# Order of the mask matmuls and the adjacency matmuls inside one attention unit on the tensor engine

A Trainium2 kernel in raw Bass, reviewed for correctness before it was run.

## The reference

~~~python
import numpy as np
import jax
import jax.numpy as jnp
def _softmax(x, axis=-1):
    return jax.nn.softmax(x, axis=axis)
def _gelu(x):
    return jax.nn.gelu(x, approximate=True)
def _silu(x):
    return jax.nn.silu(x)
def _sigmoid(x):
    return jax.nn.sigmoid(x)
def _layernorm(x, axis=-1, eps=1e-05):
    m = jnp.mean(x, axis=axis, keepdims=True)
    v = jnp.var(x, axis=axis, keepdims=True)
    return (x - m) / jnp.sqrt(v + eps)
def _scatter_add(tgt, idx, src, axis=0):
    return tgt.at[idx].add(src)
def _segment_sum(src, seg, n):
    return jax.ops.segment_sum(src, seg, n)
kernel_name = 'mk_adj_ffn_d1_adj_r2_437445'
def setup_inputs(seed: int=0):
    np.random.seed(seed)
    _w = jnp.asarray
    def _rec_inputs():
        import jax
        import jax.numpy as jnp
        _gk = jax.random.key(seed)
        x = -0.0002928 + 1 * jax.random.normal(jax.random.fold_in(_gk, 1), (2048, 512), jnp.float32)
        _a = jax.random.bernoulli(jax.random.fold_in(_gk, 2), 0.0078125, (2048, 2048))
        _af = _a.astype(jnp.float32)
        adj = _af
        return (x, adj)
    x, adj = _rec_inputs()
    def _L0_gnn_setup():
        import jax, jax.numpy as jnp
        import numpy as np
        N = 2048
        D_IN = 512
        H = 16
        DH = D_IN // H
        ALPHA = 0.2
        MASK_VAL = -65500.0
        key = jax.random.key(seed)
        ks = jax.random.split(key, 7)
        x = jax.random.normal(ks[0], (N, D_IN), dtype=jnp.float32)
        adj = jax.random.randint(ks[1], (N, N), 0, 2).astype(jnp.float32)
        s = 1.0 / np.sqrt(D_IN)
        W_seq = jax.random.normal(ks[2], (D_IN, D_IN), dtype=jnp.float32) * s
        a1 = jax.random.normal(ks[3], (DH,), dtype=jnp.float32) / np.sqrt(DH)
        a2 = jax.random.normal(ks[4], (DH,), dtype=jnp.float32) / np.sqrt(DH)
        W_out = jax.random.normal(ks[5], (D_IN, D_IN), dtype=jnp.float32) * s
        b_out = jax.random.normal(ks[6], (D_IN,), dtype=jnp.float32) * 0.01
        return {'x': x, 'adj': adj, 'W_seq': W_seq, 'a1': a1, 'a2': a2, 'W_out': W_out, 'b_out': b_out}
    _L0_gnn_all = _L0_gnn_setup()
    _L0_gnn_in = {k: v for k, v in _L0_gnn_all.items() if k in ('W_seq', 'a1', 'a2', 'W_out', 'b_out')}
    del _L0_gnn_all
    def _L0_ffn_setup():
        import jax, jax.numpy as jnp
        import numpy as np
        DIM = 512
        LATENT = 256
        INTER = 256
        SHARED = 2048
        E = 8
        TOPK = 2
        NGROUP = 2
        TOPKG = 1
        NORM_TOPK = True
        SCALE = 1.0
        B, S = (2, 512)
        def relu2(x):
            r = jnp.maximum(x, 0.0)
            return r * r
        key = jax.random.key(seed)
        ks = jax.random.split(key, 8)
        def w(k, shape, std=0.02):
            return jax.random.normal(k, shape, dtype=jnp.float32) * std
        return {'x': jax.random.normal(ks[0], (B, S, DIM), dtype=jnp.float32), 'gate': w(ks[1], (E, DIM)), 'corr_bias': jnp.zeros((E,), jnp.float32), 'w1': w(ks[2], (E, INTER, LATENT)), 'w2': w(ks[3], (E, LATENT, INTER)), 'fc1_w': w(ks[4], (LATENT, DIM)), 'fc2_w': w(ks[5], (DIM, LATENT)), 'up_w': w(ks[6], (SHARED, DIM)), 'down_w': w(ks[7], (DIM, SHARED))}
    _L0_ffn_all = _L0_ffn_setup()
    _L0_ffn_in = {k: v for k, v in _L0_ffn_all.items() if k in ('gate', 'corr_bias', 'w1', 'w2', 'fc1_w', 'fc2_w', 'up_w', 'down_w')}
    del _L0_ffn_all
    return {'x': x, 'adj': adj, 'L0_gnn_W_seq': _L0_gnn_in['W_seq'], 'L0_gnn_a1': _L0_gnn_in['a1'], 'L0_gnn_a2': _L0_gnn_in['a2'], 'L0_gnn_W_out': _L0_gnn_in['W_out'], 'L0_gnn_b_out': _L0_gnn_in['b_out'], 'L0_ffn_gate': _L0_ffn_in['gate'], 'L0_ffn_corr_bias': _L0_ffn_in['corr_bias'], 'L0_ffn_w1': _L0_ffn_in['w1'], 'L0_ffn_w2': _L0_ffn_in['w2'], 'L0_ffn_fc1_w': _L0_ffn_in['fc1_w'], 'L0_ffn_fc2_w': _L0_ffn_in['fc2_w'], 'L0_ffn_up_w': _L0_ffn_in['up_w'], 'L0_ffn_down_w': _L0_ffn_in['down_w']}
def reference(x, adj, L0_gnn_W_seq, L0_gnn_a1, L0_gnn_a2, L0_gnn_W_out, L0_gnn_b_out, L0_ffn_gate, L0_ffn_corr_bias, L0_ffn_w1, L0_ffn_w2, L0_ffn_fc1_w, L0_ffn_fc2_w, L0_ffn_up_w, L0_ffn_down_w):
    import jax
    import jax.numpy as jnp
    def _L0_gnn_ref(x, adj, W_seq, a1, a2, W_out, b_out):
        import jax, jax.numpy as jnp
        import numpy as np
        N = 2048
        D_IN = 512
        H = 16
        DH = D_IN // H
        ALPHA = 0.2
        MASK_VAL = -65500.0
        seq = (x @ W_seq).reshape(N, H, DH)
        score1 = jnp.einsum('nhd,d->hn', seq, a1)
        score2 = jnp.einsum('nhd,d->hn', seq, a2)
        scores = score1[:, :, None] + score2[:, None, :]
        scores = jax.nn.leaky_relu(scores, negative_slope=ALPHA)
        scores = scores + (1.0 - adj)[None, :, :] * MASK_VAL
        attn = jax.nn.softmax(scores, axis=-1)
        hidden = jnp.einsum('hij,jhd->ihd', attn, seq).reshape(N, D_IN)
        hidden = hidden @ W_out + b_out
        return jax.nn.elu(hidden)
    def _L0_ffn_ref(x, gate, corr_bias, w1, w2, fc1_w, fc2_w, up_w, down_w):
        import jax, jax.numpy as jnp
        import numpy as np
        DIM = 512
        LATENT = 256
        INTER = 256
        SHARED = 2048
        E = 8
        TOPK = 2
        NGROUP = 2
        TOPKG = 1
        NORM_TOPK = True
        SCALE = 1.0
        B, S = (2, 512)
        def relu2(x):
            r = jnp.maximum(x, 0.0)
            return r * r
        Bv, Sv, D = x.shape
        xf = x.reshape(-1, D)
        N = xf.shape[0]
        scores = jax.nn.sigmoid(xf.astype(jnp.float32) @ gate.T)
        sfc = scores + corr_bias
        gs = E // NGROUP
        if NGROUP > 1:
            group_scores = jax.lax.top_k(sfc.reshape(N, NGROUP, gs), 2)[0].sum(-1)
            gidx = jax.lax.top_k(group_scores, TOPKG)[1]
            gmask = jnp.zeros((N, NGROUP), sfc.dtype).at[jnp.arange(N)[:, None], gidx].set(1.0)
            smask = jnp.repeat(gmask, gs, axis=1)
            sfc = jnp.where(smask > 0, sfc, 0.0)
        sel = jax.lax.top_k(sfc, TOPK)[1]
        top_scores = jnp.take_along_axis(scores, sel, axis=1)
        if NORM_TOPK:
            top_scores = top_scores / (top_scores.sum(-1, keepdims=True) + 1e-20)
        flat = sel.reshape(-1)
        perm = jnp.argsort(flat, stable=True)
        sorted_eid = flat[perm]
        scores_sorted = top_scores.reshape(-1)[perm]
        tok = perm // TOPK
        lat = xf @ fc1_w.T
        xs = lat[tok]
        out = jnp.zeros_like(xs)
        for e in range(E):
            he = relu2(xs @ w1[e].T) @ w2[e].T
            out = jnp.where((sorted_eid == e)[:, None], he, out)
        out = out * scores_sorted[:, None]
        comb = jnp.zeros((N, LATENT), out.dtype).at[tok].add(out)
        routed = comb @ fc2_w.T * SCALE
        shared = relu2(xf @ up_w.T) @ down_w.T
        return (routed + shared).reshape(Bv, Sv, D)
    x = x + _L0_gnn_ref(_layernorm(x, axis=-1), adj, L0_gnn_W_seq, L0_gnn_a1, L0_gnn_a2, L0_gnn_W_out, L0_gnn_b_out)
    x = x + _L0_ffn_ref(_layernorm(x, axis=-1)[None], L0_ffn_gate, L0_ffn_corr_bias, L0_ffn_w1, L0_ffn_w2, L0_ffn_fc1_w, L0_ffn_fc2_w, L0_ffn_up_w, L0_ffn_down_w)[0]
    return x
_drawn_inputs = setup_inputs
def setup_inputs(seed=0):
    import zlib
    import numpy as np
    out = dict(_drawn_inputs(seed))
    spreads = {'L0_ffn_corr_bias': (0.0, 0.8)}
    factors = {'L0_gnn_b_out': 6.335,
     'L0_ffn_gate': 8.0,
     'L0_ffn_w1': 8.0,
     'L0_ffn_w2': 8.0,
     'L0_ffn_fc1_w': 8.0,
     'L0_ffn_fc2_w': 8.0,
     'L0_ffn_up_w': 8.0,
     'L0_ffn_down_w': 8.0}
    for name, (base, spread) in spreads.items():
        noise = np.random.default_rng([zlib.crc32(name.encode()), seed]).standard_normal(out[name].shape)
        drawn = base * np.exp(spread * noise) if base else spread * noise
        out[name] = jnp.asarray(drawn.astype(out[name].dtype))
    for name, factor in factors.items():
        out[name] = (out[name] * factor).astype(out[name].dtype)
    return out
~~~

## The kernel before

This version passed the check below.

Parts that the change does not touch are left out, as marked.

~~~python
from contextlib import ExitStack
import concourse.bass as bass
from concourse import mybir
f32 = mybir.dt.float32
f16 = mybir.dt.float16
f8 = mybir.dt.float8e4
f32r = mybir.dt.float32r
u8 = mybir.dt.uint8
u32 = mybir.dt.uint32
i32 = mybir.dt.int32
ALU = mybir.AluOpType
ACT = mybir.ActivationFunctionType
AX = mybir.AxisListType
P = 128
N = 2048
D = 512
H = 16
DH = D // H
T = N // P
KD = D // P
W1 = DH + 1
WD = 2 * W1
WV = 2 * WD
IC = 1024
IT = IC // P
NIC = N // IC
MB = 4
AG = 4
UNITS = H * NIC
DVE_J = 6
E, LAT, INTER, SH = 8, 256, 256, 2048
TC = 512
NC_ = N // TC
TT = TC // P
KL, KI, FS = LAT // P, INTER // P, SH // P
STEPS = NC_ * FS
TILES = (2 * N + E * (P - 1)) // P
EARLY, LAGX = 12, 3
EPS = 1e-5
ALPHA = 0.2
STEEP = 2.0 ** 60
ONE8, MINUS8 = 56, 128
T_A = 12
VTOP = 2.0 ** 15
def build(nc, x, adjT, w_seqT, a_cols, a_mask, w_out, b_out, gateT, corr, w1T, w2T, fc1T, fc2T, upT, downT,
          ident_in, lower_in, tri_in, iota_in, out):
    s1_dram = nc.dram_tensor("s1_rows", (H, N), f32, kind="Internal").ap()
    x1_dram = nc.dram_tensor("x1_rows", (N, D), f32, kind="Internal").ap()
    xs_dram = nc.dram_tensor("sorted_latent_rows", (TILES * P, LAT), f32, kind="Internal").ap()
    y_dram = nc.dram_tensor("sorted_expert_rows", (TILES * P, LAT), f32, kind="Internal").ap()
    ctx = ExitStack()
    with ctx:
        def sem(name):
            return ctx.enter_context(nc.semaphore(name))
        bank = [ctx.enter_context(nc.psum_tensor(f"bank{i}", [P, 512], f32)) for i in range(8)]
# ... lines 56 to 58 left out
        WORDS = (nc.sbuf_usable_end - SB0) // 4
        O_ARENA = T * H * W1
        hid_t = place("hid", 0, [O_ARENA])
        arena = place("arena", O_ARENA, [WORDS - O_ARENA])
        def at(off, words, dt=f32):
            v = arena[:, off - O_ARENA:off - O_ARENA + words]
            return v if dt == f32 else v.bitcast(dt)
        O_ADJ, O_V, O_M, O_VS, O_VT, O_S1B, O_SUM = O_ARENA, 16640, 24832, 41216, 43328, 44384, 46432
        O_SMALL = O_SUM + 4 * IT * WD
# ... lines 68 to 131 left out
        O_SMALL_END = top[0]
# ... lines 133 to 149 left out
        X_BANK = [bank[0], bank[1], bank[5]]
        SEQ_BANK = [bank[2], bank[3]]
        WA_BANK = bank[7]
        ST_BANK = [bank[4], bank[7]]
        ROW_BANK = [bank[4], bank[5], bank[0], bank[1]]
        DEG_BANK = [bank[6], bank[7]]
        TOP_BANK = bank[6]
        X_GROUPS = ((0, 2), (2, 4), (4, 8), (8, 12), (12, 16))
# ... lines 158 to 518 left out
        BROWS, BLOW = 64, 32
# ... lines 520 to 552 left out
        def normalise(pool, t):
            pool.wait_ge(rden_ready, 1 if t < IT else 2)
            if t == 2:
                pool.wait_ge(wo_low, 1)
# ... lines 557 to 582 left out
        PAIRS = H // 2
# ... lines 584 to 588 left out
        GROUPS = [(0, 3), (3, 3), (6, 2)]
        GROUP_OF = [(g, i - GROUPS[g][0]) for i in range(IT) for g in [min(i // 3, 2)]]
        with nc.Block() as block:
# ... lines 592 to 659 left out
                compare_rows(0, DVE_J + 8, T)
                copy_v(12)
                nc.scalar.copy(bias_now[:, 1, :], step_bias[:, 1, :]).then_inc(bias_copied, 1)
                act.wait_ge(bias_copied, 2)
                act.wait_ge(s1_staged[1], 16)
                compare_rows(1, DVE_J, DVE_J + 2)
                copy_v(13)
                split_first(0, slice(0, T_A))
                compare_rows(1, DVE_J + 2, DVE_J + 3)
                copy_v(14)
                compare_rows(1, DVE_J + 3, DVE_J + 5)
                copy_v(15)
                compare_rows(1, DVE_J + 5, DVE_J + 6)
                split_first(1, slice(T_A, T))
                compare_rows(1, DVE_J + 6, T)
                split_high(0, 1)
                compare(0, 2)
                compare(0, 3)
                with act.Fori(0, PAIRS - 1) as p:
                    body(p, False)
                act.wait_ge(wo_loaded, 16)
                act.wait_ge(c2_loaded, 48)
                act.wait_ge(lo_ready, H + 1)
                act.wait_ge(unit_in_psum, UNITS - 2)
                nc.scalar.copy(wo_parts[:, 0, :, :], wo_sb)
                nc.scalar.copy(bout_high[0:BROWS, :], bout_sb[0:BROWS, :]).then_inc(wo_high, 1)
                act.wait_ge(wo_low, 1)
                copy_h(act, 0)
                copy_h(act, 1)
            @block.vector
            def _(dve):
                apply_empty_rows = setup_dve(dve)
                def compare(p, k):
                    dve.wait_ge(s1_staged[k % 2], 32 * p + 16 * (k // 2 + 1))
                    for j in range(DVE_J):
                        last = nc.vector.tensor_scalar(mu8[:, k, j, :], s1b[:, k % 2, :],
                                                       neg_s2[:, 2 * p + k % 2, j:j + 1], float(ONE8), ALU.is_gt, ALU.mult)
                    last.then_inc(dve_compared, 1)
                def mask_own(p, k):
                    cols = slice((k // 2) * IC // 4, (k // 2 + 1) * IC // 4)
                    dve.wait_ge(dve_compared, 4 * p + k + 1)
                    nc.vector.tensor_tensor(mw[:, k, 0:DVE_J, :], mw[:, k, 0:DVE_J, :], adjw[:, 0:DVE_J, cols],
                                            ALU.bitwise_and).then_inc(own_masked, 1)
                def mask_acts(p, k):
                    cols = slice((k // 2) * IC // 4, (k // 2 + 1) * IC // 4)
                    dve.wait_ge(act_compared, 4 * p + k + 1)
                    dve.wait_ge(own_masked, 4 * p + k + 1)
                    nc.vector.tensor_tensor(mw[:, k, DVE_J:, :], mw[:, k, DVE_J:, :], adjw[:, DVE_J:, cols],
                                            ALU.bitwise_and).then_inc(m_ready, 1)
                def collect(p, k):
                    dve.wait_ge(sums_free, 4 * p + k + 1)
                    for g, (t0, n) in enumerate(GROUPS):
                        last = nc.vector.reduce_sum(
                            sums[:, k % 2, t0:t0 + n, :],
                            bank[3 * (k % 2) + g][:, 0:n * WV].rearrange("p (t s c) -> p t c s", t=n, s=2), AX.X)
                    last.then_inc(sums_ready, 1)
                def low_values(p, b):
                    dve.wait_ge(hi_copied, 2 * p + b + 2)
                    nc.vector.tensor_tensor(vs[:, b, :, WD:], vtmp, vs[:, b, :, 0:WD], ALU.subtract).then_inc(lo_ready, 1)
                def low_first(part, tiles):
                    dve.wait_ge(hi_copied, part + 1)
                    nc.vector.tensor_tensor(vs[:, 0, tiles, WD:], vtmp[:, tiles, :], vs[:, 0, tiles, 0:WD],
                                            ALU.subtract).then_inc(lo_ready, 1)
                def products_first(tiles):
                    n = tiles.stop - tiles.start
                    dve.wait_ge(v_copied, T)
                    for c, val in enumerate((bval, nval)):
                        nc.vector.tensor_tensor(vtmp[:, tiles, c * W1:c * W1 + DH], v_sb[:, tiles, 0:DH],
                                                val[:, tiles, 0:1].to_broadcast([P, n, DH]), ALU.mult)
                        last = nc.vector.tensor_copy(vtmp[:, tiles, c * W1 + DH:(c + 1) * W1], val[:, tiles, 0:1])
                    last.then_inc(prod_ready, 1)
                def split_low():
                    dve.wait_ge(wo_high, 1)
                    nc.vector.tensor_tensor(wo_parts[:, 1, :, :], wo_sb, wo_parts[:, 0, :, :].bitcast(f32), ALU.subtract)
                    steps[0] += 1
                    nc.vector.memset(bout_parts.bitcast(f32), 0.0).then_inc(dve_step, 1)
                    dve.wait_ge(dve_step, steps[0])
                    nc.vector.tensor_copy(bout_parts[0:1, :], bout_high[0:1, :].bitcast(f32))
                    nc.vector.tensor_tensor(bout_parts[BLOW:BLOW + 1, :], bout_sb[BLOW:BLOW + 1, :],
                                            bout_high[BLOW:BLOW + 1, :].bitcast(f32), ALU.subtract)
                    nc.vector.tensor_scalar(ones_r, ident2, 0.0, 1.0, ALU.mult, ALU.add).then_inc(wo_low, 1)
                def body(p, last=False, first=False):
                    for k in range(4):
                        if last and k == 2:
                            dve.wait_ge(sums_free, UNITS)
                            nc.vector.reciprocal(rden[:, 0:IT, :], hid[:, 0:IT, :, DH]).then_inc(rden_ready, 1)
                            split_low()
                        if last and k == 3:
                            low_of_h(dve, 0)
                            low_of_h(dve, 1)
                        if k or not first:
                            dve.wait_ge(unit_in_psum, 4 * p + k + 1)
                            collect(p, k)
                        if not last:
                            if k >= 2:
                                low_values(p + 1, k % 2)
                            compare(p + 1, k)
                            mask_own(p + 1, k)
                        if k == 0:
                            mask_acts(p, 3)
                        elif not last:
                            mask_acts(p + 1, k - 1)
                dve.sem_inc(sums_ready, 2)
                dve.wait_ge(seq_in_psum, 8)
                compare(0, 0)
                mask_own(0, 0)
                compare(0, 1)
                mask_own(0, 1)
                mask_acts(0, 0)
                low_first(0, slice(0, T_A))
                products_first(slice(T_A, T))
                low_first(1, slice(T_A, T))
                compare(0, 2)
                mask_acts(0, 1)
                apply_empty_rows((2,))
                low_values(0, 1)
                apply_empty_rows((3,))
                mask_own(0, 2)
                dve.wait_ge(unit_in_psum, 1)
                collect(0, 0)
                mask_acts(0, 2)
                compare(0, 3)
                mask_own(0, 3)
                body(0, first=True)
                with dve.Fori(1, PAIRS - 1) as p:
                    body(p)
                body(PAIRS - 1, last=True)
            @block.gpsimd
            def _(pool):
                setup_pool(pool)
                def products(p, b, tiles=slice(0, T)):
                    h = 2 * p + b
                    vh = v_sb.rearrange("p t (h d) -> p t h d", h=H)[:, :, h, :]
                    n = tiles.stop - tiles.start
                    for c, val in enumerate((bval, nval)):
                        nc.gpsimd.tensor_tensor(vtmp[:, tiles, c * W1:c * W1 + DH], vh[:, tiles, :],
                                                val[:, tiles, bass.ds(h, 1)].to_broadcast([P, n, DH]), ALU.mult)
                        last = nc.gpsimd.tensor_copy(vtmp[:, tiles, c * W1 + DH:(c + 1) * W1], val[:, tiles, bass.ds(h, 1)])
                    last.then_inc(prod_ready, 1)
                def combine(p, k):
                    h = 2 * p + k % 2
                    tiles = slice((k // 2) * IT, (k // 2 + 1) * IT)
                    pool.wait_ge(sums_ready, 4 * p + k + 3)
                    for c in range(2):
                        last = nc.gpsimd.tensor_tensor(
                            scaled[:, k % 2, :, c * W1:(c + 1) * W1], sums[:, k % 2, :, c * W1:(c + 1) * W1],
                            coef[:, h, tiles, c:c + 1].to_broadcast([P, IT, W1]), ALU.mult)
                    last.then_inc(scaled_step, 1)
                    pool.wait_ge(scaled_step, 4 * p + k + 1)
                    nc.gpsimd.tensor_tensor(hid[:, tiles, h, :], scaled[:, k % 2, :, 0:W1],
                                            scaled[:, k % 2, :, W1:], ALU.add).then_inc(sums_free, 1)
                def body(p, first):
                    for k in range(4):
                        pool.wait_ge(dve_compared, 4 * p + k + 4)
                        if k or not first:
                            combine(p - (k == 0), (k - 1) % 4)
                        if k % 2 == 0:
                            pool.wait_ge(lo_ready, 2 * (p + 1) + k // 2 + 1)
                            products(p + 1, k // 2)
                pool.sem_inc(sums_free, 2)
                pool.wait_ge(bn_ready, 1)
                pool.wait_ge(v_copied, T_A)
                products(0, 0, slice(0, T_A))
                pool.wait_ge(v_copied, T)
                pool.wait_ge(lo_ready, 2)
                products(0, 1)
                body(0, True)
                with pool.Fori(1, PAIRS - 1) as p:
                    body(p, False)
                combine(PAIRS - 2, 3)
                combine(PAIRS - 1, 0)
                combine(PAIRS - 1, 1)
                normalise(pool, 0)
                normalise(pool, 1)
                combine(PAIRS - 1, 2)
                normalise(pool, 2)
                combine(PAIRS - 1, 3)
            @block.tensor
            def _(pe):
                setup_pe(pe)
                for p in range(PAIRS):
                    for k in range(4):
                        b = k % 2
                        if p == 0 and k == 0:
                            pe.wait_ge(lo_ready, 1)
                        elif k < 2:
                            pe.wait_ge(lo_ready, 2 * p + b + 2)
                        if p == PAIRS - 1 and k == 3:
                            pe.wait_ge(c2_loaded, 48)
                            transpose_h(pe, 0)
                            transpose_h(pe, 1)
                        pe.wait_ge(sums_ready, 4 * p + k + 1)
                        pe.wait_ge(m_ready, 4 * p + k + 1)
                        def products(i, tokens):
                            g, slot = GROUP_OF[i]
                            o = bank[3 * (k % 2) + g][:, slot * WV:(slot + 1) * WV]
                            od = o.rearrange("p (s c) -> p s c", s=2)[:, :, W1:WD]
                            for j in tokens:
                                last = nc.tensor.matmul(o, m8[:, k, j, i * P:(i + 1) * P], vs[:, b, j, :],
                                                        start=(j == 0), stop=(j == T - 1))
                                for ja in (tokens if j == tokens[0] else ()):
                                    nc.tensor.matmul(
                                        od, adj8[:, ja, (k // 2) * IC + i * P:(k // 2) * IC + (i + 1) * P],
                                        vs[:, b, ja, :].rearrange("p (s c) -> p s c", s=2)[:, :, W1:WD],
                                        start=False, stop=False, skip_group_check=True)
                            return last
                        ahead = [t0 for t0, n in GROUPS] if p == 0 and k == 0 else []
                        for i in ahead:
                            if i == ahead[-1]:
                                pe.wait_ge(v_copied, T - 1)
                            products(i, range(T_A))
                        if ahead:
                            pe.wait_ge(lo_ready, 2)
                        for i in ahead:
                            products(i, range(T_A, T))
                        for i in range(IT):
                            if i not in ahead:
                                last = products(i, range(T))
                        last.then_inc(unit_in_psum, 1)
                pe.wait_ge(wo_low, 1)
                pe.wait_ge(sums_ready, UNITS + 1)
                project_tile(pe, 0)
        def project_sync(sp):
            def store(t):
                sp.wait_ge(x1_ready, t + 1)
                sp.dma_start(x1_dram[t * P:(t + 1) * P, :], x1[:, t, :]).then_inc(
                    x1_stored if t < EARLY else x1_stored_late, 16)
            sp.wait_ge(zero_filled, 16)
            sp.dma_start(ident3, ident_in[:, :]).then_inc(late_consts, 16)
            sp.dma_start(tri, tri_in[:, :]).then_inc(late_consts, 16)
            sp.dma_start(corr_sb, corr[None, :].to_broadcast([P, E])).then_inc(late_consts, 16)
            sp.dma_start(lower_sb.rearrange("p e f -> p (e f)"), lower_in[None, :].to_broadcast([P, E * E])
                         ).then_inc(late_consts, 16)
            sp.dma_start(iota, iota_in[None, :].to_broadcast([P, TILES])).then_inc(late_consts, 16)
            for t in range(2, T):
                store(t - 2)
                sp.dma_start(xr[:, t % 2, :], x[t * P:(t + 1) * P, :]).then_inc(xr_loaded[t % 2], 16)
            sp.wait_ge(x1_stored, 16 * EARLY)
            sp.wait_ge(xn2_ready, EARLY)
            sp.dma_start(fc1_sb, fc1T.rearrange("(k p) l -> p k l", p=P)).then_inc(fc1_loaded, 16)
            for t in range(T - 2, T):
                store(t)
            sp.wait_ge(y_in_psum, T)
            sp.dma_start(acc_first, x1_dram[0:TC, :].rearrange("(t p) d -> p t d", p=P)).then_inc(x1_loaded[0], 16)
            sp.wait_ge(x1_stored_late, 16 * (T - EARLY))
        def project_act(act):
            half = FS // 2
            def elu_parts(t):
                act.wait_ge(y_in_psum, t + 1)
                if t >= 2:
                    act.wait_ge(x1_ready, t - 1)
                nc.scalar.activation(neg[:, t % 2, :], bank[2 + t % 2][:, :], ACT.Relu, scale=-1.0).then_inc(neg_step, 1)
                nc.scalar.activation(pos[:, t % 2, :], bank[2 + t % 2][:, :], ACT.Relu).then_inc(pos_ready, 1)
                act.wait_ge(neg_step, t + 1)
                nc.scalar.activation(neg[:, t % 2, :], neg[:, t % 2, :], ACT.Exp, scale=-1.0).then_inc(e_ready, 1)
            def norm(t):
                act.wait_ge(std2_ready, 3 * t + 3)
                if t >= 2:
                    act.wait_ge(xt2_in_psum, t - 1)
                nc.scalar.activation(xn2[:, t % 2, :], x1[:, t, :], ACT.Identity, bias=std2[:, t:t + 1],
                                     scale=rstd2[:, t:t + 1]).then_inc(xn2_ready, 1)
            def high_of_xt(t):
                act.wait_ge(xt2_in_psum, t + 1)
                nc.scalar.copy(xt[t // TT][:, 0, :, (t % TT) * P:(t % TT + 1) * P],
                               bank[4 + t % 2][:, :].rearrange("p (k n) -> p k n", k=KD)).then_inc(xth_copied, 1)
            for t in range(T):
                if 2 <= t + 1 < T:
                    copy_h(act, t + 1)
                elu_parts(t)
                if t == T - 2:
                    act.wait_ge(up_loaded, 16 * KD)
                    act.wait_ge(x1_stored, 16 * EARLY)
                    act.wait_ge(xn2_ready, EARLY)
                    high_a(act, 0)
                    high_a(act, 1)
                if t in (2, 4, 6, 8):
                    k = t // 2 - 1
                    act.dma_start(up_sb[:, k, :], upT[k * P:(k + 1) * P, :]).then_inc(up_loaded, 16)
                if t == 10:
                    act.dma_start(down_sb[:, 0:half, :], downT[0:half * P, :].rearrange("(f p) n -> p f n", p=P)
                                  ).then_inc(down_loaded[0], 16)
                if t >= LAGX:
                    high_of_xt(t - LAGX)
                if t >= 2:
                    norm(t - 2)
            act.dma_start(down_sb[:, half:, :], downT[half * P:, :].rearrange("(f p) n -> p f n", p=P)).then_inc(down_loaded[1], 16)
            norm(T - 2)
            relu(act, 0)
            high_of_xt(T - 3)
            norm(T - 1)
            high_a(act, 2)
            high_b(act, 0)
            relu(act, 1)
            high_h(act, 0)
            high_of_xt(T - 2)
            high_a(act, 3)
            high_b(act, 1)
            act.wait_ge(fc1_loaded, 16)
            act.wait_ge(x1_stored_late, 16 * (T - EARLY))
            act.wait_ge(xn2_ready, T)
            nc.scalar.copy(fcg[:, :, 0:LAT], fc1_sb)
            nc.scalar.copy(fcg[:, :, LAT:LAT + E], gate_sb).then_inc(fcg_high, 1)
            relu(act, 2)
            high_h(act, 1)
            high_of_xt(T - 1)
            high_a(act, 4)
            high_b(act, 2)
        def project_pool(pool):
            nc.gpsimd.memset(minus_one, -1.0)
            nc.gpsimd.memset(minus_half, -0.5).then_inc(ones_ready, 1)
            pool.wait_ge(ones_ready, 2)
            def root(t):
                pool.wait_ge(var2_ready, t + 1)
                nc.gpsimd.tensor_tensor(rstd2[:, t:t + 1], std2[:, t:t + 1], minus_half, ALU.pow).then_inc(std2_ready, 1)
                pool.wait_ge(std2_ready, 3 * t + 1)
                nc.gpsimd.tensor_tensor(std2[:, t:t + 1], mv2[:, t, 0:1], rstd2[:, t:t + 1], ALU.mult).then_inc(std2_ready, 1)
                pool.wait_ge(std2_ready, 3 * t + 2)
                nc.gpsimd.tensor_tensor(std2[:, t:t + 1], std2[:, t:t + 1], minus_one, ALU.mult).then_inc(std2_ready, 1)
            for t in range(T + 3):
                if t == 3:
                    normalise(pool, 3)
                if 3 <= t < T - 1:
                    normalise(pool, t + 1)
                if t >= 3:
                    root(t - 3)
        def project_dve(dve, step):
            nc.vector.reciprocal(rden[:, IT:, :], hid[:, IT:, :, DH]).then_inc(rden_ready, 1)
            def residual(t):
                dve.wait_ge(xr_loaded[t % 2], 16 * (t // 2 + 1))
                dve.wait_ge(pos_ready, t + 1)
                dve.wait_ge(hn_ready, t + 1)
                step(nc.vector.scalar_tensor_tensor(out=x1[:, t, :], in0=xr[:, t % 2, :], scalar=-1.0,
                                                    in1=pos[:, t % 2, :], op0=ALU.add, op1=ALU.add))
                dve.wait_ge(e_ready, t + 1)
                nc.vector.tensor_tensor(x1[:, t, :], x1[:, t, :], neg[:, t % 2, :], ALU.add).then_inc(x1_ready, 1)
                dve.wait_ge(x1_ready, t + 1)
                step(nc.vector.bn_stats(stat62[:, t % 2, :], x1[:, t, :]))
                step(nc.vector.bn_aggr(mv2[:, t, :], stat62[:, t % 2, :]))
                nc.vector.tensor_scalar(std2[:, t:t + 1], mv2[:, t, 1:2], EPS, None, ALU.add).then_inc(var2_ready, 1)
            def low_of_xt(t):
                dve.wait_ge(xth_copied, t + 1)
                cols = slice((t % TT) * P, (t % TT + 1) * P)
                nc.vector.tensor_tensor(xt[t // TT][:, 1, :, cols], bank[4 + t % 2][:, :].rearrange("p (k n) -> p k n", k=KD),
                                        xt[t // TT][:, 0, :, cols].bitcast(f32), ALU.subtract).then_inc(xtl_ready, 1)
            for t in range(T):
                if 2 <= t + 1 < T:
                    low_of_h(dve, t + 1)
                if t == T - 1:
                    low_a(dve, 0)
                    low_a(dve, 1)
                if t >= 1:
                    residual(t - 1)
                if t >= LAGX + 1:
                    low_of_xt(t - LAGX - 1)
            residual(T - 1)
            low_of_xt(T - 4)
            low_a(dve, 2)
            square(dve, 0)
            low_of_xt(T - 3)
            low_b(dve, 0)
            square(dve, 1)
            low_h(dve, 0)
            low_of_xt(T - 2)
            low_a(dve, 3)
            low_b(dve, 1)
            dve.wait_ge(fcg_high, 1)
            nc.vector.tensor_tensor(fcg[:, :, LAT + E:LAT + 2 * E], gate_sb, fcg[:, :, LAT:LAT + E].bitcast(f32), ALU.subtract)
            nc.vector.tensor_tensor(fcg[:, :, LAT + 2 * E:], fc1_sb, fcg[:, :, 0:LAT].bitcast(f32),
                                    ALU.subtract).then_inc(fcg_ready, 1)
            square(dve, 2)
            low_h(dve, 1)
            low_of_xt(T - 1)
            low_a(dve, 4)
            low_b(dve, 2)
        def project_pe(pe):
            def transpose_x(t):
                pe.wait_ge(xn2_ready, t + 1)
                if t >= 2:
                    pe.wait_ge(xtl_ready, t - 1)
                for k in range(KD):
                    last = nc.tensor.transpose(bank[4 + t % 2][:, k * P:(k + 1) * P], xn2[:, t % 2, k * P:(k + 1) * P], ident2)
                last.then_inc(xt2_in_psum, 1)
            for t in range(T):
                if 2 <= t + 1 < T:
                    transpose_h(pe, t + 1)
                if t:
                    project_tile(pe, t)
                if t >= LAGX:
                    transpose_x(t - LAGX)
            up(pe, 0)
            transpose_x(T - 3)
            up(pe, 1)
            transpose_x(T - 2)
            up(pe, 2)
            transpose_x(T - 1)
        def spread(a, n):
            return a.rearrange("p (t o) -> p t o", o=1).to_broadcast([P, T, n])
        fc1_sb = place("fc1_sb", 0, [KD, LAT])
        sa = place("up_parts", 1024, [2, 2, KD, P], f32r)
        sb_ = place("down_parts", 3072, [2, 2, D], f32r)
        relu_sb = place("relu_sb", 5120, [2, TC])
        FCG = 2 * LAT + 2 * E
# ... lines 1062 to 1087 left out
        ORDER = (0, 1, 4, 5, 6, 7, 2, 3)
# ... lines 1089 to 1102 left out
        FINAL = (12, 13, 14, 15, 0, 1, 2, 3, 4, 5, 6, 7, 8, 9, 10, 11)
# ... lines 1104 to 1127 left out
        TERMS = ((0, 0), (0, 1), (1, 0))
# ... lines 1129 to 1178 left out
        with nc.Block() as block:
# ... lines 1180 to 1344 left out
            def _(dve):
# ... lines 1346 to 1350 left out
                def evict(c, tiles=range(TT)):
                    dve.wait_ge(x1_loaded[c % 2], 16 * (c // 2 + 1))
                    for t in tiles:
                        if t < TT - 1:
                            dve.wait_ge(ob_full, (TT - 1) * c + t + 1)
                        else:
                            dve.wait_ge(down_done, FS * (c + 1))
                        tt(accs[c][:, t, :], ob[t][:, :], accs[c][:, t, :], ALU.add).then_inc(acc_done, 1)
# ... lines 1359 to 1562 left out
            def _(pe):
                def latent(t):
                    pe.wait_ge(fcg_ready, 1)
                    if t < 2:
                        pe.wait_ge(xtl_ready, T - 1 + t)
                    else:
                        pe.wait_ge(lat_copied, t - 1)
                    b, cols = bank[4 + t % 2], slice((t % TT) * P, (t % TT + 1) * P)
# ... lines 1571 to 1619 left out
                def expert_up(j):
                    pe.wait_ge(xsT_ready, j + 1)
                    if j >= 2:
                        pe.wait_ge(eh_ready, j - 1)
                    else:
                        pe.wait_ge(acc_done, 2 * TT + j + 1)
                    product(UB[j % 2], xsT[:, j % 2], epair, expert_of[j], 0).then_inc(eup_in_psum, 1)
# ... lines 1627 to 1633 left out
                def expert_down(i):
                    pe.wait_ge(ehT_ready, i + 1)
                    if i >= 2:
                        pe.wait_ge(ey_ready, i - 1)
                    else:
                        pe.wait_ge(acc_done, 2 * TT + i + 3)
                    product(VB[i % 2], ehT[:, i % 2], epair, expert_of[i], 1).then_inc(ey_in_psum, 1)
# ... lines 1641 to 1649 left out
                def fc2(f):
# ... lines 1651 to 1654 left out
                    if u >= 1:
                        pe.wait_ge(fin_done, u)
                    o = ob[t - (T - TT)] if u < 0 else bank[5]
                    for n, (k, a, b) in enumerate([(k, a, b) for k in range(KL) for a, b in TERMS]):
                        last = nc.tensor.matmul(o[:, :], combT[:, j % 2, a, i, k, :], fc2_parts[:, b, k, :],
# ... lines 1660 to 1699 left out
_INS = ["x", "adjT", "w_seqT", "a_cols", "a_mask", "w_out", "b_out", "gateT", "corr", "w1T", "w2T", "fc1T", "fc2T", "upT",
        "downT", "ident", "lower", "tri", "iota"]
def kernel(**inputs):
# ... lines 1703 to 1706 left out
    data = {
# ... lines 1708 to 1710 left out
        "a_cols": np.stack([np.tile(g["L0_gnn_a1"], P // DH), np.tile(g["L0_gnn_a2"], P // DH)], axis=1),
# ... lines 1712 to 1729 left out
    for name in _INS:
        a = np.ascontiguousarray(data[name])
        arrays[f"in_{name}"] = a
        args.append(nc.dram_tensor(f"in_{name}", a.shape, mybir.dt.from_np(a.dtype), kind="ExternalInput").ap())
    args.append(nc.dram_tensor("out_0", (N, D), f32, kind="ExternalOutput").ap())
# ... lines 1735 to 1738 left out
~~~

## The change

Each attention unit builds, for eight row tiles, a 132-column product of the steepness mask with the split values, and adds a 66-column product of the adjacency with part of the same values. The change issues the two products for one token tile next to each other, instead of running all adjacency products right after the first mask product. Both now read `vs[:, b, j, :]` back to back, and short and long matmuls alternate so that weight loads can hide behind the streaming. The set of products and the accumulated sum stay the same.

~~~diff
--- before.py
+++ after.py
@@ -856,9 +856,9 @@
                             od = o.rearrange("p (s c) -> p s c", s=2)[:, :, W1:WD]
                             for j in tokens:
                                 last = nc.tensor.matmul(o, m8[:, k, j, i * P:(i + 1) * P], vs[:, b, j, :],
                                                         start=(j == 0), stop=(j == T - 1))
-                                for ja in (tokens if j == tokens[0] else ()):
+                                for ja in (j,):
                                     nc.tensor.matmul(
                                         od, adj8[:, ja, (k // 2) * IC + i * P:(k // 2) * IC + (i + 1) * P],
                                         vs[:, b, ja, :].rearrange("p (s c) -> p s c", s=2)[:, :, W1:WD],
                                         start=False, stop=False, skip_group_check=True)
~~~

## The check

The check is the build for the chip, then a run in the instruction-level simulator with its race detector on. The run must end, and the outputs must be finite and agree with the reference within bounds. The ways it can end:

A. it passes
B. a data race: two accesses to the same memory (SBUF, PSUM or DRAM) that nothing orders, a PSUM bank conflict among them
C. a semaphore race: a wait that different increments can meet, or an increment or clear that is not ordered with a wait and can change what the wait sees
D. deadlock or hang: instructions wait on each other for ever, whether the build finds the cycle, the simulator stops, or the run times out
E. NaN or inf turns up in an output or on the way
F. wrong values: finite, but they differ from the reference by more than the check allows
G. a read of memory that was never written or still holds another tile's data, or an access out of bounds
H. the build refuses the kernel: no space, an operand or instruction that the hardware rules do not allow, or a check of the builder such as low-precision accumulation
I. the chip stops the program with an error

## The review, before the run

**What moves.** Only the PE order inside `products(i, tokens)` changes. Before, a call issued main(j0), then every adjacency matmul of the range, then the remaining main matmuls. Now it issues main(j), adj(j) for each j. A call over all tokens therefore ends main(15), adj(15), where it used to end with main(15).

**Completion signal (least trust).** `last` is assigned only by the main matmul: `last = nc.tensor.matmul(o, ...)`. The adjacency call's result is dropped. The unit then signals `last.then_inc(unit_in_psum, 1)`, where `last` is main(15) of i = 7. Tile 7 is never in `ahead` = [0, 3, 6], so this holds for all 32 units.

Previously nothing of the unit followed that instruction. Now adj(15) of i = 7 is issued after it. PE completes in order, so the increment covers everything up to main(15) and not the adjacency matmul behind it.

**Reader of the bank.** DVE runs `dve.wait_ge(unit_in_psum, 1)` and then `collect(0, 0)`. For `GROUPS[2] = (6, 2)` it reads `bank[2][:, 0:264]`. The uncovered matmul writes slot 1 of that bank, which starts at column 132. With W1 = 33 and WD = 66, `od` covers columns 165–197 and 231–263, all inside the read.

No other wait stands between them: `sums_free` comes from Pool, and the remaining waits concern earlier work. A PE write and a DVE read of the same bank and quadrants are unordered. By the Trainium skill's PSUM page, that pairing is also a bank collision if the two overlap in time.

In time the matmul would probably finish first. It streams 66 columns, tens of nanoseconds, while DVE first reduces two groups of 396 elements. The values would then likely be right, but a detector that follows semaphores has no edge to accept.

**Second exposure: `vs`.** At k = 2, DVE waits `unit_in_psum >= 4p+3`, and `low_values(p + 1, 0)` writes `vs[:, 0, :, WD:]`. The trailing adjacency matmul of that unit reads `vs[:, 0, 15, ...]` columns 33–65 and 99–131. The second range lies in the overwritten half. `hi_copied` is ACT's signal and does not visibly cover this last PE read. The same holds at k = 3 with b = 1.

**PSUM accumulation: safe.** `start` on main(0) clears the bits of the whole bank. Each slot's adj(15) is issued before the next slot of its bank starts, so no open sum loses its bits. The `ahead` tiles 0, 3 and 6 lie in three different banks. Main(j) sets the bits of all 132 columns before adj(j) adds.

**Group check: probably safe.** adj(15) now follows `stop=True`, with `start=False, stop=False, skip_group_check=True`. The same flags already passed in mid-group. On the chip, by the PSUM page, `last_mm` has no observable effect, so accumulation continues.

**Input readiness: safe.** In the `ahead` part, tokens 0–11 wait for `lo_ready` 1 and tokens 12–15 for `lo_ready` 2. `ja = j` never leaves the call's token range. The mask is still covered by `m_ready`.

**Mask reuse: safe.** Rewriting `mu8[:, k]` is gated by the unit's signal. Only main matmuls read `m8`, and all of them are complete by then.

**Bank reuse by PE: safe.** The next unit on the same three banks waits on `sums_ready`, and its writes follow the stray matmul in PE order.

**Counts: safe.** There is still one increment per unit, 32 in total, and no wait changed. No deadlock or semaphore race is introduced.

**Shapes and numerics: safe.** Operands, slices and dtypes are unchanged. Only the order of the fp32 accumulation differs.

Chances: A 7%, B 86%, C 1%, D 0.5%, E 0.5%, F 2%, G 1.5%, H 1%, I 0.5%.

Forecast: B.

## The result

The version failed with a data race.

~~~text
PsumBankConflict: PSUM bank conflict (core 0): DVE READ(bank2) and the earlier PE WRITE(bank2) both use PSUM bank 2, partitions 0-31, and nothing orders them: the earlier instruction is PE instruction #626 and engine DVE is only synchronized with PE instructions through #625. Two engines may not access one 2048-byte PSUM bank within the same 32-partition quadrant at the same time, reads included and whether or not their bytes overlap (here partitions 0-127 on PE and 0-127 on DVE): the bank is one single-ported RAM per partition and the hardware does not arbitrate. On trn2 the NEFF runs to completion and NRT reports TRAINIUM_NC_ERROR_TYPE_PSUM_COLLISION (NRT_EXEC_COMPLETED_WITH_ERR, code 1004), a colliding read can return corrupted data and a colliding Activation or DVE write is mostly dropped; measured for every pairing of a PE write, an Activation read or write and a DVE read or write in one block, clean across quadrants and across banks. Order the two with a semaphore wait, or put them on different banks. (neuron-cc's scheduler fences such pairs, in a pass concourse does not run; Tile serializes the accesses to each PSUM bank.)
Prior Instruction I-2075 :  PE Matmult out=[dt.float32@bank2_set+165:[[512, 128], [66, 2], [1, 33]]] in=[dt.float16@arena_50_set+67549:[[89532, 128], [66, 2], [1, 33]], dt.float8e4@arena_50_set+31616:[[179064, 128], [1, 128]]] start_tensor_calc=False stop_tensor_calc=False tile_size=(128, 128) tile_position=(0, 0) 
Current Instruction I-740 : DVE TensorReduce out=[dt.float32@arena_50_set+38380:[[44766, 128], [1, 132]]] in=[dt.float32@bank2_set:[[512, 128], [132, 2], [1, 66], [66, 2]]] op=AluOpType.add axis=AxisListType.X  update:S[sums_ready]++1
~~~

## The repair

A later version passed the same check. Against the failing version:

~~~diff
--- before.py
+++ after.py
@@ -848,26 +848,33 @@
                             pe.wait_ge(c2_loaded, 48)
                             transpose_h(pe, 0)
                             transpose_h(pe, 1)
                         pe.wait_ge(sums_ready, 4 * p + k + 1)
                         pe.wait_ge(m_ready, 4 * p + k + 1)
                         def products(i, tokens):
                             g, slot = GROUP_OF[i]
                             o = bank[3 * (k % 2) + g][:, slot * WV:(slot + 1) * WV]
                             od = o.rearrange("p (s c) -> p s c", s=2)[:, :, W1:WD]
+                            def masked(j):
+                                return nc.tensor.matmul(o, m8[:, k, j, i * P:(i + 1) * P], vs[:, b, j, :],
+                                                        start=(j == 0), stop=(j == T - 1))
+                            def neighbours(j):
+                                return nc.tensor.matmul(
+                                    od, adj8[:, j, (k // 2) * IC + i * P:(k // 2) * IC + (i + 1) * P],
+                                    vs[:, b, j, :].rearrange("p (s c) -> p s c", s=2)[:, :, W1:WD],
+                                    start=False, stop=False, skip_group_check=True)
                             for j in tokens:
-                                last = nc.tensor.matmul(o, m8[:, k, j, i * P:(i + 1) * P], vs[:, b, j, :],
-                                                        start=(j == 0), stop=(j == T - 1))
-                                for ja in (j,):
-                                    nc.tensor.matmul(
-                                        od, adj8[:, ja, (k // 2) * IC + i * P:(k // 2) * IC + (i + 1) * P],
-                                        vs[:, b, ja, :].rearrange("p (s c) -> p s c", s=2)[:, :, W1:WD],
-                                        start=False, stop=False, skip_group_check=True)
+                                if j == 0:
+                                    masked(j)
+                                    neighbours(j)
+                                else:
+                                    neighbours(j)
+                                    last = masked(j)
                             return last
                         ahead = [t0 for t0, n in GROUPS] if p == 0 and k == 0 else []
                         for i in ahead:
                             if i == ahead[-1]:
                                 pe.wait_ge(v_copied, T - 1)
                             products(i, range(T_A))
                         if ahead:
                             pe.wait_ge(lo_ready, 2)
                         for i in ahead:
~~~

## Why

**The lines.** The change replaces `for ja in (tokens if j == tokens[0] else ()):` with `for ja in (j,):`. Each adjacency matmul is now issued right behind the mask matmul of the same token tile. Only the mask matmul is kept as `last = nc.tensor.matmul(o, ...)`. The result of the adjacency call is dropped, and the unit signals with `last.then_inc(unit_in_psum, 1)`.

**Before the change.** All adjacency matmuls of a call stood behind its first mask matmul. The call for i = 7 covers `range(T)`, since tile 7 is not in `ahead`. Its final PE instruction was therefore the mask matmul of j = 15, which carries the increment. Nothing of the unit came after the signal.

**After the change.** The call ends with mask(15) and then adjacency(15). The increment sits on the second-to-last instruction. A waiter on `unit_in_psum` is ordered only after mask(15).

**How this matches the message.**
- The DVE is synchronized with PE through #625, and the conflicting write is #626, one instruction later.
- Tile i = 7 has g = 2 and slot 1, so its output starts at column 132. `od` skips W1 = 33 columns, which gives 165, as printed in `bank2_set+165` with runs `[66, 2], [1, 33]`.
- The adjacency operand starts at 31616 = 15·2048 + 7·128, if `adj8` lies at the start of the arena with 2048 bytes per token tile. That is j = 15, i = 7, k // 2 = 0.
- The `vs` operand starts at 67549. With O_VS at 2·(41216 − 8448) = 65536 in half words, the rest is 2013 = 15·132 + 33, so b = 0 and j = 15. Together these give k = 0.
- The reader is a `reduce_sum` in `collect`. Its output 38380 is O_SUM's 37984 plus 396 = 6·66, the third group, which covers t0 = 6. It reads columns 0–263 of bank 2, which include both ranges of `od`.

The reads of banks 0 and 1 in the same `collect` raise nothing. Their last writers belong to tiles 2 and 5, which PE issues before mask(15) of tile 7.

**The repair.** For j > 0 it issues `neighbours(j)` first and then `last = masked(j)`. The last instruction of the unit is again a mask matmul, and it is the one that carries the increment. Matmuls complete in program order, so the signal now covers both products. This is a cure: it gives the read a real order after the write.

The order at j = 0 stays `masked(j)` and then `neighbours(j)`. `masked(0)` has `start=True`; in the reverse order it would overwrite the adjacency term of j = 0 (not run). Moving the two calls into helper functions has nothing to do with the fault.

Assigning the adjacency matmul to `last` would also move the signal behind the whole unit (not run).

**What stays open.** The same gap existed at the end of every unit, and the stray matmul also read `vs[:, b, 15, ...]` after the signal. `low_values(p + 1, b)` writes part of that range after waiting for `unit_in_psum` and `hi_copied`. The run stopped at the PSUM conflict, so whether this would have been reported is not run. It also depends on ACT lines left out. The message does not print p. A unit issues 8·32 = 256 of these matmuls, so with p = 1 the stray one of k = 0 would be at least the 1280th; #626 therefore means p = 0 if that number counts PE instructions from the start, and `collect(0, 0)` is the first such read in DVE order.

## On a chip

It can do harm: the PSUM page of the Trainium skill says the chip does not arbitrate a PE write against a VectorE read of the same bank and quadrant, so an overlap ends in status 1004 and can return wrong data. The two must meet in time, and here the DVE reduces two other banks first while one short matmul finishes, so in practice they may never overlap; no chip run is shown.

## The review in hindsight

The review was right and put 86% on B. The step that decided it was "`last` is assigned only by the main matmul", followed by asking what PE still issues after the instruction that carries the increment. It then named the reader as the third group of `collect(0, 0)`, bank 2, and worked out columns 165–197 and 231–263. The message shows the same bank, the same start column and a one-instruction gap, #626 against #625.

It also separated the likely value from the order: the matmul would probably finish first, yet no semaphore edge exists. That kept it from choosing F or A. The accumulation argument is consistent with the repaired version, which still issues `masked(0)` ahead of `neighbours(0)` and passed. The second exposure it named, on `vs`, was not reached by the run and stays unproved.

## What to carry to other kernels

When instructions of a group are reordered, find the one that carries the completion increment and list what the same engine still issues for that group after it. A semaphore on a matmul covers that matmul and the ones before it, never one issued behind it, however short. Check the PSUM bank it writes, and also the SBUF operands it still reads. When moving the signalling instruction back to the end, keep the `start=True` matmul first in its accumulation group.
